# A change to a kernel

A Trainium2 kernel in raw Bass. Each change is traced through the code before it is run; then its result is given, and at the end why.

## The inputs

The reference program's inputs, by name, type and shape:

~~~text
x: float32 [8, 2048, 128]
adj: float32 [8, 2048, 2048]
L0_gnn_W: float32 [128, 128]
L0_gnn_b: float32 [128]
L1_gnn_WQ: float32 [128, 128]
L1_gnn_WK: float32 [128, 128]
L1_gnn_p: float32 [128]
L2_gnn_weight: float32 [128, 128]
L2_gnn_bias: float32 [128]
L3_gnn_W: float32 [128, 128]
L3_gnn_b: float32 [128]
~~~

## The kernel

This version passes the check below. Parts that the changes do not touch are left out, as marked.

~~~python
import concourse.bass as bass
from concourse import mybir
from contextlib import ExitStack
import numpy as np
F32 = mybir.dt.float32
F16 = mybir.dt.float16
BF16 = mybir.dt.bfloat16
I32 = mybir.dt.int32
ALU = mybir.AluOpType
ACT = mybir.ActivationFunctionType
AX = mybir.AxisListType
P = 128
BANK = 512
QUAD = 32
# ... lines 15 to 19 left out
NORM_BOUND = 1.01 * P
def halves(words):
    return words.bitcast(F16).rearrange("p (n e) -> p n e", e=2)
def build(nc, x, adj, w0, b0, wq, wk, p, w2, b2, w3, b3, out):
    B, N, D = x.shape
    T = N // P
    CHUNKS = N // BANK
    PER = BANK // P
    STEPS = T // PER
    GROUPS = QUAD
# ... lines 30 to 35 left out
    RANK = [KIND[:g].count(KIND[g]) for g in range(GROUPS)]
    assert N_OF["A"] == N_ACT
    RING = 2
    assert N_OF["A"] % RING == 0 and N_OF["D"] % RING == 0
    HALF = N // 2
    HALF_TILES = T // 2
    UNITS = 2 * T
    PIECES = 4
    RAWS = 4
    AHEAD = 1
    PLACES = T * GROUPS
# ... lines 47 to 60 stand in the diff
    q_kept = nc.dram_tensor("q_kept", (B, P, N), F32, kind="Internal").ap()
    q_pair_kept = nc.dram_tensor("q_pair_kept", (B, P, N), F32, kind="Internal").ap()
    k_kept = nc.dram_tensor("k_kept", (B * T, P, P), F32, kind="Internal").ap()
    k_pair_kept = nc.dram_tensor("k_pair_kept", (B * T, P, P), F32, kind="Internal").ap()
    with ExitStack() as ctx:
        def sb(name, shape, dt=F32):
            return ctx.enter_context(nc.sbuf_tensor(name, shape, dt))
        def sem(name):
            return ctx.enter_context(nc.semaphore(name))
        big = sb("big", [P, 8 * RING, N])
        ring = {"D": big[:, 0:4 * RING, :], "A": big[:, 4 * RING:8 * RING, :]}
        q_bufs = [sb(f"q_f32_{i}", [P, N]) for i in range(2)]
        pair_bufs = [sb(f"q_pair_{i}", [P, N]) for i in range(2)]
# ... lines 74 to 85 stand in the diff
        def q_of(b):
# ... lines 87 to 96 stand in the diff
            return raw(c)[:, 0:BANK]
        def q_new(c):
            return raw(c)[:, BANK:2 * BANK]
# ... lines 100 to 127 left out
        first = sb("first", [P, 10])
# ... lines 129 to 140 left out
        score = ctx.enter_context(nc.psum_tensor("score", [P, CHUNKS, BANK], F32))
        turn = [ctx.enter_context(nc.psum_tensor(f"turn{i}", [P, BANK], F32)) for i in range(2)]
        acc = [ctx.enter_context(nc.psum_tensor(f"acc{i}", [P, BANK], F32)) for i in range(2)]
# ... lines 144 to 160 left out
        raw_abs_summed = sem("raw_abs_summed")
# ... lines 162 to 169 left out
        gx_loaded = [sem(f"gx{s}_loaded") for s in range(STEPS)]
# ... lines 171 to 175 left out
        layer_projected = sem("layer_projected")
        layer_summed = sem("layer_summed")
# ... lines 178 to 181 left out
        layer_output = sem("layer_output")
        out_stored = sem("out_stored")
# ... lines 184 to 188 left out
        pair_stored = sem("pair_stored")
# ... lines 190 to 196 stand in the diff
        scores_read = sem("scores_read")
# ... lines 198 to 204 left out
        acc_free = sem("acc_free")
# ... lines 206 to 218 left out
        MULTIPLY_AT = {10: 0, 14: 1, 18: 2, 23: 3}
# ... lines 220 to 224 left out
        def has_pool_row(c, t):
# ... lines 226 to 243 stand in the diff
        OPENING, FIRST, LAST, CLOSING = -2, -1, B - 2, B - 1
        def one_of(c, *which):
            return c in which
        def block_of(c, t):
            return c * T + (T + t)
        def layer_of(c, name):
            if one_of(c, OPENING):
                return 0
            if one_of(c, CLOSING):
                return {"layer2": 3 * B - 2, "layer3": 3 * B - 1}[name]
            return c * 3 + {"layer2": 2, "layer3": 3, "layer0": 4}[name]
        def step_of(c, name, s):
            return layer_of(c, name) * STEPS + s
        def piece_of(c, name, s, i, more=0):
            return layer_of(c, name) * (STEPS * T) + (s * T + i + more)
# ... lines 259 to 276 stand in the diff
            return k // len(SLOTS) * GROUPS + EVICT[SLOTS[k % len(SLOTS)]]
        def sum_place(u):
            k = 2 * u
            return k // len(SLOTS) * GROUPS + SUM_UNIT[SLOTS[k % len(SLOTS)]]
        def units_where(c, holds):
            if one_of(c, OPENING, LAST, CLOSING):
                return []
            return [u for u in range(UNITS) if holds(u)]
        def turn_uses(c):
            uses = []
            for place in range(PLACES):
                for k in range(2):
                    uses += [("unit", u, k) for u in units_where(c, lambda u: slot_place(2 * u + k) == place)]
# ... lines 290 to 296 left out
        def turn_use(c, use):
# ... lines 298 to 302 left out
            opened += len(USES[FIRST])
            if one_of(c, CLOSING):
                return opened + (B - 2) * len(USES[MIDDLE]) + len(USES[LAST]) + USES[CLOSING][use]
            return c * len(USES[MIDDLE]) + (opened + USES[kind_of(c)][use])
        def weight_use(m, cc):
# ... lines 308 to 313 stand in the diff
            if one_of(c, FIRST):
                return 2
            if one_of(c, CLOSING):
                return 2 * B
            return c * 2 + {"layer2": 3, "layer0": 4}[name]
# ... lines 319 to 336 left out
        def _(sp):
# ... lines 338 to 345 left out
            nodes = x.rearrange("b (t p) f -> b p t f", p=P)
            x2_nodes = x2_kept.rearrange("(b t) p f -> b p t f", t=T)
# ... lines 348 to 353 left out
            def store_turned(b, u, src):
                first = b * (STEPS * T) + (u // 2 // PER * T + u % 2 * HALF_TILES)
                cols = slice(u // 2 % PER * P, (u // 2 % PER + 1) * P)
                return sp.dma_start(turned_rows[:, bass.ds(first, HALF_TILES), cols], src)
            def load_raw(c, u):
# ... lines 359 to 367 left out
                else:
                    sp.wait_ge(turn_full[1], turn_use(c, ("unit", u - 1, 1)) + 1)
                    sp.wait_ge(raw_summed, unit_of(b, u))
                    sp.wait_ge(raw_abs_summed, unit_of(b, u))
                sp.dma_start(raw(c), half_rows(b, u)).then_inc(raw_loaded, 16)
            def load_piece(c, name, s, i):
# ... lines 374 to 380 stand in the diff
                sp.wait_ge(k_stored, qk_step(c + 1, t // PER) * 16 + 16)
                sp.wait_ge(pair_stored, split_of(c + 1, t // PER, 1) * 16 + 16)
                n = block_of(c, t)
                if not one_of(c, FIRST) or t > 1:
                    for kind in "AD":
                        sp.wait_ge(rows_ready[kind], (c * T + (T + t - 1)) * N_OF[kind])
                    done = pool_rows(c, t - 1) if t > 0 else pool_rows(c - 1, T - 1)
                    if done > 0:
                        sp.wait_ge(pool_row_ready, done)
                    done = sum_rows(c, t - 1) if t > 0 else sum_rows(c - 1, T - 1)
                    if done > 0:
                        sp.wait_ge(pool_sum_row_ready, done)
                sp.dma_start(k_cols[:, t % 2, :], k_kept[n]).then_inc(k_loaded[t % 2], 16)
                sp.dma_start(k_pair_cols[:, t % 2, :], k_pair_kept[n]).then_inc(k_loaded[t % 2], 16)
# ... lines 395 to 420 stand in the diff
            def store_qk(c, place):
                b = c + 2
                for s in qk_at(c, place, "q_store"):
                    sp.wait_ge(turn_free[1], turn_use(c, ("q", s)) + 1 + AHEAD)
                    sp.dma_start(q_kept[b, :, s * BANK:(s + 1) * BANK], q_new(c)).then_inc(q_stored, 16)
                for s in qk_at(c, place, "k_store"):
                    sp.wait_ge(turn_free[1], turn_use(c, ("k", s)) + 1 + AHEAD)
# ... lines 428 to 439 left out
            def side(c, place):
                for u in units_where(c, lambda u: evict_place(2 * u + 1) + 1 == place):
                    sp.wait_ge(turn_free[1], turn_use(c, ("unit", u, 1)) + 1 + AHEAD)
                    store_turned(c + 2, u, stage(c).rearrange("p (m n) -> p m n", n=P)).then_inc(turned_stored, 16)
                for u in units_where(c, lambda u: u + 1 < UNITS and slot_place(2 * u + 1) + 1 == place):
# ... lines 445 to 478 stand in the diff
                            sp.dma_start(diag[:], diagonals[c + 2], allow_slow_non_contiguous=True) \
# ... lines 480 to 520 left out
            for k in range(2):
                sp.wait_ge(turn_free[k], UNITS + AHEAD)
            for m in range(T):
                sp.dma_start(turned_rows[:, m:STEPS * T:T, :], big[:, m, :].rearrange("p (s n) -> p s n", n=BANK)) \
# ... lines 525 to 531 stand in the diff
            for c in range(B - 2):
# ... lines 533 to 537 left out
            sp.wait_ge(out_stored, B * STEPS * 16 + AHEAD)
        @block.gpsimd
        def _(pool):
# ... lines 541 to 558 left out
            def row(c, t):
                g, u = POOL_ROW
                n = block_of(c, t)
                pool.wait_ge(scores_read, block_of(c, t) * CHUNKS + 1)
                pool.wait_ge(q_pair_loaded, (c + 2) * 16)
                pool.wait_ge(k_loaded[t % 2], (c + 1) * (T // 2 * 32) + (t // 2 * 32 + 32))
                pool.wait_ge(rows_used["D"], n * N_OF["D"] + (RANK[g] + 1))
                pool.tensor_scalar(ring["D"][:, RANK[g] % RING * 4 + u, :], pairs_of(c + 1), 3.0e38,
# ... lines 567 to 573 stand in the diff
                pool.wait_ge(q_pair_loaded, (c + 2) * 16)
                pool.wait_ge(k_loaded[t % 2], (c + 1) * (T // 2 * 32) + (t // 2 * 32 + 32))
                pool.wait_ge(rows_used["D"], n * N_OF["D"] + (RANK[g] + 1))
                pool.tensor_scalar(ring["D"][:, RANK[g] % RING * 4 + u, :], pairs_of(c + 1), 3.0e38,
# ... lines 578 to 582 left out
            def degree_roots(c):
                pool.wait_ge(degrees_ready, c + 3)
                if not one_of(c, OPENING):
# ... lines 586 to 588 left out
            def keep_roots(c):
# ... lines 590 to 596 stand in the diff
                        hold_roots(c)
                    if not one_of(c, LAST, CLOSING):
                        degree_roots(c)
                if place == KEEP_AT and not one_of(c, OPENING, CLOSING):
                    keep_roots(c)
            def attention(c):
                for place in range(PLACES):
# ... lines 604 to 610 stand in the diff
                    side(c, place)
            for place in range(PLACES):
                side(OPENING, place)
            attention(FIRST)
# ... lines 615 to 621 left out
        def _(act):
# ... lines 623 to 637 left out
            def copy_unit(c, u, k):
                if k == 0:
                    if u == 0:
                        act.wait_ge(pair_stored, split_of(c + 1, STEPS, 0) * 16)
                    else:
                        act.wait_ge(turned_stored, unit_of(c + 1, u) * 16)
                act.wait_ge(turn_full[1], turn_use(c, ("unit", u, k)) + 1)
                nc.scalar.activation(stage(c)[:, k * BANK:(k + 1) * BANK], turn[1][:], ACT.Copy).then_inc(turn_free[1], 1)
            def sum_unit(c, u):
# ... lines 647 to 668 stand in the diff
                b = c + 2
                for s in qk_at(c, place, "copy"):
# ... lines 671 to 673 left out
                    act.wait_ge(turn_full[1], turn_use(c, ("turn", s)) + 1)
                    nc.scalar.activation(x1_turned(c), turn[1][:], ACT.Copy).then_inc(turn_free[1], 1)
# ... lines 676 to 683 left out
                for i, what in enumerate(("q_high", "k_high")):
                    for s in qk_at(c, place, what):
                        if s + i > 0:
                            act.wait_ge(pair_stored, split_of(b, s, i) * 16)
                        elif not one_of(c, OPENING):
                            act.wait_ge(turned_stored, unit_of(c + 1, UNITS) * 16)
                        act.wait_ge(high_ready, split_of(b, s, i) + 1)
                        nc.scalar.activation(halves(pair_new(c))[:, :, 1], high(c), ACT.Copy, scale=(1.0, -1.0)[i]) \
                            .then_inc(high_written, 1)
            def side(c, place):
                for k in range(2):
                    for u in units_where(c, lambda u: evict_place(2 * u + k) == place):
# ... lines 696 to 702 stand in the diff
                act.wait_ge(neg_max_ready, n)
                nc.scalar.activation(att[:], att[:], ACT.Exp, bias=neg_max[:], accum_out=row_sum[:]).then_inc(exp_ready, 1)
            def copy_weights(m, cc):
                act.wait_ge(turn_full[0], weight_use(m, cc) + 1)
                nc.scalar.activation(att_turned[:, cc % 2, :], turn[0][:], ACT.Copy).then_inc(turn_free[0], 1)
            def attention(c):
                for place in range(PLACES):
# ... lines 710 to 715 left out
                    if KIND[g] == "A":
# ... lines 717 to 724 left out
                        for u in range(P // QUAD):
# ... lines 726 to 729 left out
                            ins = nc.scalar.activation(ring["A"][:, RANK[g] % RING * 4 + u, :], q_of(c + 1), ACT.Relu,
# ... lines 731 to 746 left out
        def _(dve):
# ... lines 748 to 761 left out
            for i in range(2):
                ins = nc.vector.tensor_scalar(norm2[:, i:i + 1], acc[i][:, 0:1], NORM_BOUND, None, ALU.mult)
# ... lines 764 to 806 left out
            def scale_nodes(c, name, s):
                if name == "layer3":
                    dve.wait_ge(layer_output, step_of(c, "layer2", s) + 1)
                else:
                    dve.wait_ge(gx_loaded[s], gx_loads(c, name) * 16)
                if name == "layer0":
                    dve.wait_ge(roots_ready, 3 if one_of(c, OPENING) else roots_before(c) + 4)
                else:
                    dve.wait_ge(roots_ready, roots_before(LAST) + 2 if one_of(c, CLOSING) else roots_before(c))
                if not one_of(c, OPENING):
                    dve.wait_ge(piece_used, piece_of(c, name, 0, 0, AHEAD))
# ... lines 818 to 839 stand in the diff
                        ins.then_inc(sum_begun, 1)
                ins.then_inc(layer_summed, 1)
                dve.wait_ge(layer_summed, n)
                for j in range(PER):
                    ins = nc.vector.bn_stats(stats[:, j, :], gx[:, s * PER + j, :])
                ins.then_inc(stats_ready, 1)
                dve.wait_ge(stats_ready, n)
                if n > 1:
                    dve.wait_ge(layer_output, n - 1)
                for j in range(PER):
                    ins = nc.vector.bn_aggr(moments[:, j, :], stats[:, j, :])
# ... lines 851 to 856 stand in the diff
                                                  ALU.subtract, ALU.mult)
                ins.then_inc(layer_output, 1)
# ... lines 859 to 873 left out
                nc.vector.tensor_tensor(low, (src, high(c))[i], (high(c), src)[i], ALU.subtract).then_inc(low_written, 1)
# ... lines 875 to 887 stand in the diff
                for i, what in enumerate(("q_split", "k_split")):
                    for s in qk_at(c, place, what):
                        split(c, s, i)
            def mask(n):
                dve.wait_ge(mask_loaded, n * 16 + 16)
                nc.vector.tensor_scalar(att[:], att[:], 0.0, NEG_INF, ALU.is_le, ALU.mult).then_inc(mask_ready, 1)
# ... lines 894 to 906 left out
            def norm_inputs(m, b, t):
                dve.wait_ge(exp_ready, m + 1)
                nc.vector.reciprocal(row_inv[:], row_sum[:]).then_inc(row_inv_ready, 1)
                dve.wait_ge(row_inv_ready, m + 1)
# ... lines 911 to 917 stand in the diff
                dve.wait_ge(att_output, m + AHEAD)
                nc.vector.bn_aggr(att_mom[:], att_stats[:]).then_inc(att_moments_ready, 1)
            def att_out(m, t):
                dve.wait_ge(att_rstd_ready, m + 1)
                nc.vector.tensor_scalar(att_pre[:, t % 2, :], att_pre[:, t % 2, :],
                                        att_mom[:, 0:1], att_rstd[:], ALU.subtract, ALU.mult).then_inc(att_output, 1)
            def attention(c):
                for place in range(PLACES):
# ... lines 926 to 943 left out
                    if KIND[g] == "D":
                        if RANK[g] == 0:
                            if t == 0:
                                dve.wait_ge(q_pair_loaded, (c + 2) * 16)
                                if one_of(c, FIRST):
                                    dve.wait_ge(first_turned_stored, T * 16)
                                    dve.wait_ge(piece_used, STEPS * T + AHEAD)
                            dve.wait_ge(k_loaded[t % 2], (c + 1) * (T // 2 * 32) + (t // 2 * 32 + 32))
                        dve.wait_ge(rows_used["D"], n * N_OF["D"] + (RANK[g] + 1))
                        for u in range(P // QUAD):
                            if before and u > 0 and (g, u) == masked_at(t):
# ... lines 955 to 961 stand in the diff
                                                          None, ALU.max)
                        ins.then_inc(rows_ready["D"], 1)
# ... lines 964 to 977 left out
        def _(pe):
# ... lines 979 to 993 left out
            for i in range(2):
                ins = nc.tensor.matmul(acc[i][:, 0:2], squares[:, i, :], ones, start=True, stop=True)
            ins.then_inc(norms_ready, 1)
            pe.wait_ge(scale_ready, 1)
            def turn_four(k, src):
                for j in range(PER):
                    ins = nc.tensor.transpose(turn[k][:, j * P:(j + 1) * P], src(j), ident[:])
                ins.then_inc(turn_full[k], 1)
# ... lines 1002 to 1006 left out
            def turn_unit(c, u, k):
                if k == 0:
                    pe.wait_ge(raw_loaded, unit_of(c + 1, u) * 16 + 16)
                pe.wait_ge(turn_free[1], turn_use(c, ("unit", u, k)) + AHEAD)
                turn_four(1, lambda j: raw(c)[:, (k * PER + j) * P:(k * PER + j + 1) * P])
            def add_piece(c, name, s, i):
# ... lines 1013 to 1018 stand in the diff
                    for k in range(2):
                        pe.wait_ge(turn_free[k], UNITS + AHEAD)
                    turned = big[:, i, s * BANK:(s + 1) * BANK]
                else:
                    pe.wait_ge(piece_loaded[i % PIECES], (layer_of(c, name) - 1) * (STEPS * T // PIECES * 16) +
                               (s * (T // PIECES) + i // PIECES + 1) * 16)
                    turned = piece[:, i % PIECES, :]
                nc.tensor.matmul(acc[1][:], scaled(c)[:, i, :], turned, start=(i == 0), stop=(i == T - 1)) \
                    .then_inc(piece_used, 1)
            def add_self(c, name, s):
                pe.wait_ge(gs_ready, layer_of(c, name) * STEPS + s + 1)
                for j in range(PER):
                    nc.tensor.matmul(acc[1][:, j * P:(j + 1) * P], scaled(c)[:, s * PER + j, :], ident[:], start=False, stop=False)
# ... lines 1032 to 1052 stand in the diff
                        nc.tensor.matmul(turn[1][:], w_sb[name][:], x1_turned(c), start=True, stop=True) \
                            .then_inc(turn_full[1], 1)
            def side(c, place):
# ... lines 1056 to 1082 stand in the diff
            def score_rows(c, t, g):
# ... lines 1084 to 1090 stand in the diff
                if lent:
                    pe.wait_ge(lent_row_ready, lent_before(c, t, g) + 1)
                for cc in range(CHUNKS):
                    if g == 0:
                        pe.wait_ge(scores_read, n * CHUNKS + (cc + 1))
                    for part in range(2 if kind == "D" or lent else 1):
                        for u in range(P // QUAD):
# ... lines 1098 to 1103 left out
                            ins = nc.tensor.matmul(score[QUAD * u:QUAD * (u + 1), cc, :],
# ... lines 1105 to 1111 left out
            def attention(c):
                for place in range(PLACES):
                    t, g = divmod(place, GROUPS)
                    before = t > 0 or not one_of(c, FIRST)
                    m = c * T + (T + t - 1)
                    if before and g in TURN_AT:
                        if TURN_AT[g] == 0:
                            pe.wait_ge(exp_ready, m + 1)
# ... lines 1120 to 1127 stand in the diff
                first_unit(u)
            for place in range(PLACES):
                side(OPENING, place)
            attention(FIRST)
# ... lines 1132 to 1163 left out
~~~

## The check

Each version is built for the chip and then run in the instruction-level simulator with its race detector on. The run must end, and the outputs must be finite and agree with the reference within bounds. A version can fail by a data race, a semaphore race, a deadlock, NaN or inf, wrong values, a read of memory that it has not written, or a refusal by the build. The simulator fills memory that was never written with NaN and refuses most reads of bytes that still belong to an earlier tile. The race detector takes semaphore waits and drains, with what follows from them, as order. Queue order serves between TensorE's matmuls and transposes, except in the row-tile case below; on another engine it does not order a compute instruction's write after an earlier compute instruction's read, whatever the distance. It also counts as data races, when nothing orders them, two engines on one PSUM bank and 32-partition quadrant, reads included; two matmuls from different row tiles of one tiling mode into one bank and quadrant; and two Pool instructions in which different Q7 cores both read or both write the same 16 partitions, the cores being counted from each operand's start partition. A wait on an engine's compute instruction covers its earlier compute instructions. Most reads of SBUF or PSUM bytes last written under another tensor's name are refused, padding included.

## Change 1, to the kernel above

~~~diff
--- before.py
+++ after.py
@@ -47,14 +47,46 @@
     SLOTS = [0, 6, 10, 14, 18, 23, 28]
     EVICT = {0: 4, 6: 9, 10: 13, 14: 17, 18: 22, 23: 27, 28: 31}
     SUM_UNIT = {0: 3, 6: 8, 10: 12, 14: 16, 18: 21, 23: 25, 28: 33}
-    BLOCK = {"layer2": 2, "layer3": 6, "layer0": 10}
-    PIECES_AT = {-4: [0, 1, 2], 0: [3, 4, 5], 1: [6], 4: [7], 10: [8, 9], 14: [10], 18: [11], 23: [12, 13, 14, 15]}
-    SELF_AT, TURNED_AT, PROJECT_AT, SUM_AT, ROOT_AT, NORM_OUT_AT, STORE_AT = 18, 28, 28, 31, 33, 40, 41
-    SCALE_AT = {"layer2": [-25, -20, -15, -10], "layer3": [-5, -3, -1, 11], "layer0": [-5, -3, -1, 16]}
-    BIAS_AT, FIRST_LOAD_AT = 20, -8
-    QK = {"turn": 46, "copy": 49, "q": 50, "q_out": 54, "k": 55, "q_store": 56, "q_split": 58, "k_out": 59,
-          "q_high": 61, "k_store": 61, "q_pair_store": 62, "k_split": 76, "k_high": 78, "k_pair_store": 79}
-    X1_AT, X2_AT, X0_AT = 28, 34, 45
+    LAYERS = ("layer2", "layer3", "layer0")
+    STEP_END = {"layer2": [70, 106, 142, 174], "layer3": [210, 247, 279, 316], "layer0": [352, 384, 422, 454]}
+    FIRST_PIECE_AT = 38
+    ALL_SLOTS = [t * GROUPS + at for t in range(T) for at in SLOTS]
+    ENDS = [STEP_END[name][s] for name in LAYERS for s in range(STEPS)]
+    assert all(end in ALL_SLOTS for end in ENDS)
+    def slots_of(k):
+        first = FIRST_PIECE_AT if k == 0 else ENDS[k - 1] + 4
+        return [at for at in ALL_SLOTS if first <= at < ENDS[k]]
+    PIECE_PLACE = {(name, s): [slots_of(n * STEPS + s)[i * len(slots_of(n * STEPS + s)) // T] for i in range(T)]
+                   for n, name in enumerate(LAYERS) for s in range(STEPS)}
+    def slot_from(place):
+        return min(at for at in ALL_SLOTS if at >= place)
+    def sum_offset(end):
+        return 4 if end % GROUPS == 0 else 3
+    SUM_PLACE = {(name, s): STEP_END[name][s] + sum_offset(STEP_END[name][s]) for name in LAYERS for s in range(STEPS)}
+    ROOT_AFTER, NORM_OUT_AFTER, STORE_AFTER, X0_AFTER, BIAS_BEFORE, LOAD_BEFORE = 5, 12, 13, 17, 8, 4
+    SCALE_PLACE = {"layer2": [31, 33, 35, 37],
+                   "layer3": [STEP_END["layer2"][-1] + at for at in (-1, 1, 3, 15)],
+                   "layer0": [STEP_END["layer3"][-1] + at for at in (-1, 1, 3, 20)]}
+    LOAD_PLACE = {"layer2": FIRST_PIECE_AT - 8, "layer3": STEP_END["layer2"][-1] - LOAD_BEFORE,
+                  "layer0": STEP_END["layer3"][-1] - LOAD_BEFORE}
+    def qk_places(s):
+        at = {"turn": slot_from(STEP_END["layer0"][s] + 17)}
+        at["copy"] = at["turn"] + 3
+        at["q"] = slot_from(at["turn"] + 4)
+        at["q_out"] = at["q"] + 4
+        at["k"] = slot_from(at["q"] + 4)
+        at["k_out"] = at["k"] + 4
+        at["q_store"] = at["q_out"] + 2
+        at["q_split"] = at["q_out"] + 4
+        at["k_store"] = at["k_out"] + 2
+        at["q_high"] = at["q_split"] + 3
+        at["q_pair_store"] = at["q_high"] + 1
+        at["k_split"] = at["q_pair_store"] + (4 if s == STEPS - 1 else 14)
+        at["k_high"] = at["k_split"] + 2
+        at["k_pair_store"] = at["k_high"] + 1
+        return at
+    QK = [qk_places(s) for s in range(STEPS)]
+    X2_AT, X2_LAST_AT = 28, 34
     DIAG_AT, DEGREE_AT, DIS_AT, KEEP_AT = 9 * GROUPS - 16, 9 * GROUPS + 8, 9 * GROUPS + 9, 11 * GROUPS + 9
     adj_turned = nc.dram_tensor("adj_turned", (B * STEPS * T, P, BANK), F32, kind="Internal").ap()
     x2_kept = nc.dram_tensor("x2_kept", (B * T, P, D), F32, kind="Internal").ap()
@@ -74,12 +106,12 @@
         k_cols = sb("k_cols", [P, 2, P])
         k_pair_cols = sb("k_pair_cols", [P, 2, P])
         att = sb("att", [P, N])
-        x1 = sb("x1", [P, T, D])
-        gx = sb("gx", [P, T, D])
+        nodes_bufs = [sb(f"nodes_{i}", [P, T, D]) for i in range(2)]
         piece = sb("piece", [P, PIECES, BANK])
         att_turned = sb("att_turned", [P, 2, BANK])
         y_turned = sb("y_turned", [P, BANK])
-        unread = y_turned[:].bitcast(BF16)
+        unread = sb("unread", [P, HALF // 32], BF16)
+        unread_over = unread[:].rearrange("p (a n) -> p a n", a=1).broadcast_to([P, 32, HALF // 32])
         ident = sb("ident", [P, P])
         w_sb = {n: sb("w_" + n, [P, P]) for n in ("layer0", "q", "k", "layer2", "layer3")}
         bias = {n: sb("bias_" + n, [P, P]) for n in ("layer0", "layer2", "layer3")}
@@ -87,10 +119,14 @@
             return q_bufs[b % 2][:]
         def pairs_of(b):
             return pair_bufs[b % 2][:]
+        def nodes_of(b):
+            return nodes_bufs[b % 2]
         def scaled(c):
             return q_bufs[c % 2][:].rearrange("p (t f) -> p t f", f=D)
         def raw(c):
             return pair_bufs[c % 2][:, 0:HALF]
+        def raw_parts(c):
+            return raw(c).rearrange("p (a n) -> p a n", a=32)
         def stage(c):
             return pair_bufs[c % 2][:, HALF:N]
         def x1_turned(c):
@@ -190,7 +226,6 @@
         q_loaded = sem("q_loaded")
         q_pair_loaded = sem("q_pair_loaded")
         k_loaded = [sem(f"k{i}_loaded") for i in range(2)]
-        x1_ready = sem("x1_ready")
         x2_stored = [sem(f"x2_{i}_stored") for i in range(2)]
         rows_ready = {"D": sem("vector_rows_ready"), "A": sem("scalar_rows_ready")}
         rows_used = {"D": sem("vector_rows_used"), "A": sem("scalar_rows_used")}
@@ -226,18 +261,20 @@
             return t > 0 or not one_of(c, FIRST)
         def pool_rows(c, t):
             return max(c * T + (T + t - 1), 0)
-        SUM_ROW = (30, 3)
+        SUM_ROW_PART = 3
         def sums_at(c, t):
-            return steps_at(c, t * GROUPS + SUM_AT, SUM_AT)
+            return [(name, s) for name in side_layers(c) for s in range(STEPS) if SUM_PLACE[name, s] // GROUPS == t]
         def has_sum_row(c, t):
             return len(sums_at(c, t)) > 0
+        def sum_row_group(c, t):
+            return [SUM_PLACE[step] % GROUPS - 1 for step in sums_at(c, t)]
         def sum_rows(c, t):
             return sum(has_sum_row(a, k) for a in range(FIRST, c + 1) for k in range(T) if a < c or k < t)
         LENT_ROWS = [(18, 3), (7, 3)]
         def lent_rows(c, t):
             if not units_where(c, lambda u: slot_place(2 * u) // GROUPS == t):
                 return []
-            return LENT_ROWS[:1 if steps_at(c, t * GROUPS + SELF_AT, SELF_AT) else 2]
+            return LENT_ROWS[:1 if has_sum_row(c, t) else 2]
         def lent_before(c, t, g):
             return sum(len(lent_rows(a, k)) for a in range(FIRST, c + 1) for k in range(T) if a < c or k < t) + \
                 sum(h < g for h, _ in lent_rows(c, t))
@@ -259,18 +296,15 @@
         def side_layers(c):
             return (["layer2", "layer3"] if not one_of(c, OPENING, FIRST) else []) + \
                 (["layer0"] if not one_of(c, LAST, CLOSING) else [])
-        def start_of(name, s):
-            return (BLOCK[name] + s) * GROUPS
-        def steps_at(c, place, at):
-            return [(name, s) for name in side_layers(c) for s in range(STEPS) if place == start_of(name, s) + at]
-        def steps_turned(c, place):
-            done = [step_of(c, name, s) + 1 for name in side_layers(c) for s in range(STEPS)
-                    if start_of(name, s) + TURNED_AT < place]
-            return max(done, default=None)
+        def steps_at(c, place, after):
+            return [(name, s) for name in side_layers(c) for s in range(STEPS) if place == STEP_END[name][s] + after]
+        def pieces_at(c, place):
+            return [(name, s, i) for name in side_layers(c) for s in range(STEPS) for i in range(T)
+                    if PIECE_PLACE[name, s][i] == place]
         def qk_at(c, place, what):
             if one_of(c, LAST, CLOSING):
                 return []
-            return [s for s in range(STEPS) if place == start_of("layer0", s) + QK[what]]
+            return [s for s in range(STEPS) if place == QK[s][what]]
         def slot_place(k):
             return k // len(SLOTS) * GROUPS + SLOTS[k % len(SLOTS)]
         def evict_place(k):
@@ -308,6 +342,10 @@
             return m * CHUNKS + (UNITS + cc)
         def unit_of(b, u):
             return b * UNITS + u
+        def batch_of(c, name):
+            return {"layer2": c, "layer3": c, "layer0": c + 2}[name]
+        def layer_acc(c):
+            return acc[0 if one_of(c, OPENING, CLOSING) else 1]
         def gx_loads(c, name):
             if one_of(c, OPENING):
                 return 1
@@ -374,7 +412,7 @@
                 n = piece_of(c, name, s, i)
                 if n >= STEPS * T + PIECES:
                     sp.wait_ge(piece_used, piece_of(c, name, s, i, 1 - PIECES + AHEAD))
-                b = {"layer2": c, "layer3": c, "layer0": c + 2}[name]
+                b = batch_of(c, name)
                 sp.dma_start(piece[:, i % PIECES, :], adj_turned[b * (STEPS * T) + (s * T + i)]) \
                     .then_inc(piece_loaded[i % PIECES], 16)
             def load_k(c, t):
@@ -395,26 +433,14 @@
             def load_x0(c, s):
                 if not one_of(c, OPENING, FIRST):
                     sp.wait_ge(out_stored, (c * STEPS + s + 1) * 16 + AHEAD)
-                if not one_of(c, OPENING):
-                    sp.wait_ge(x1_ready, (c + 2) * 16)
-                sp.dma_start(gx[:, s * PER:(s + 1) * PER, :], nodes[c + 2, :, s * PER:(s + 1) * PER, :]) \
+                sp.dma_start(nodes_of(c)[:, s * PER:(s + 1) * PER, :], nodes[c + 2, :, s * PER:(s + 1) * PER, :]) \
                     .then_inc(gx_loaded[s], 16)
-            def load_x2(c):
+            def load_x2(c, s):
+                sp.wait_ge(acc_free, block_of(c, 0) + AHEAD)
                 for i in range(2):
-                    sp.wait_ge(x2_stored[i], (c + 1) * (T // 2 * 16) + AHEAD)
-                if one_of(c, CLOSING):
-                    sp.wait_ge(out_stored, c * (STEPS * 16) + AHEAD)
-                else:
-                    sp.wait_ge(x1_ready, (c + 2) * 16)
-                for s in range(STEPS):
-                    sp.dma_start(gx[:, s * PER:(s + 1) * PER, :], x2_nodes[c, :, s * PER:(s + 1) * PER, :]) \
-                        .then_inc(gx_loaded[s], 16)
-            def keep_x1(c):
-                sp.wait_ge(layer_output, step_of(OPENING, "layer0", STEPS) if one_of(c, FIRST) else
-                           c * (3 * STEPS) + 2 * STEPS)
-                if not one_of(c, FIRST):
-                    sp.wait_ge(acc_free, block_of(c, 0) + AHEAD)
-                sp.dma_start(x1[:], gx[:]).then_inc(x1_ready, 16)
+                    sp.wait_ge(x2_stored[i], c * (T // 2 * 16) + ((s + 1) * PER // 2 * 16 + AHEAD))
+                sp.dma_start(nodes_of(c)[:, s * PER:(s + 1) * PER, :], x2_nodes[c, :, s * PER:(s + 1) * PER, :]) \
+                    .then_inc(gx_loaded[s], 16)
             def store_x2(m, t):
                 sp.wait_ge(att_output, m + 1 + AHEAD)
                 sp.dma_start(x2_kept[m], att_pre[:, t % 2, :]).then_inc(x2_stored[t % 2], 16)
@@ -445,34 +471,31 @@
                     load_raw(c, u + 1)
                 if place == 0 and not one_of(c, OPENING, LAST, CLOSING):
                     load_raw(c, 0)
-                for name, s in steps_at(c, place, FIRST_LOAD_AT):
-                    if s == 0 and not one_of(c, OPENING):
+                for name in side_layers(c):
+                    if place == LOAD_PLACE[name] and not one_of(c, OPENING):
                         if name == "layer0":
                             sp.wait_ge(turned_stored, (c + 2) * (UNITS * 16))
                         elif c == 0:
                             sp.wait_ge(first_turned_stored, T * 16)
                         for i in range(PIECES):
                             load_piece(c, name, 0, i)
-                for at in PIECES_AT:
-                    for name, s in steps_at(c, place, at):
-                        for i in PIECES_AT[at]:
-                            i += PIECES
-                            if s + i // T < STEPS and not one_of(c, OPENING):
-                                load_piece(c, name, s + i // T, i % T)
-                for name, s in steps_at(c, place, STORE_AT):
+                for name, s, i in pieces_at(c, place):
+                    i += PIECES
+                    if s + i // T < STEPS and not one_of(c, OPENING):
+                        load_piece(c, name, s + i // T, i % T)
+                for name, s in steps_at(c, place, STORE_AFTER):
                     if name == "layer3":
                         sp.wait_ge(layer_output, step_of(c, "layer3", s) + 1)
                         sp.dma_start(out[c, s * BANK:(s + 1) * BANK, :].rearrange("(t p) f -> p t f", p=P),
-                                     gx[:, s * PER:(s + 1) * PER, :]).then_inc(out_stored, 16)
+                                     nodes_of(c)[:, s * PER:(s + 1) * PER, :]).then_inc(out_stored, 16)
                 if "layer2" in side_layers(c):
-                    if place == X1_AT and not one_of(c, CLOSING):
-                        keep_x1(c)
-                    if place == X2_AT:
-                        load_x2(c)
+                    for s in range(STEPS):
+                        if place == (X2_LAST_AT if s == STEPS - 1 else X2_AT):
+                            load_x2(c, s)
                 if "layer0" in side_layers(c):
                     if not one_of(c, OPENING):
                         for s in range(STEPS):
-                            if place == start_of("layer3", s) + X0_AT:
+                            if place == STEP_END["layer3"][s] + X0_AFTER:
                                 load_x0(c, s)
                         if place == DIAG_AT:
                             sp.wait_ge(degrees_ready, c + 2)
@@ -525,7 +548,6 @@
                     .then_inc(first_turned_stored, 16)
             for place in range(PLACES):
                 side(OPENING, place)
-            keep_x1(FIRST)
             load_k(FIRST, 0)
             load_q(FIRST)
             attention(FIRST)
@@ -567,7 +589,7 @@
                                    k_pair_cols[:, t % 2, QUAD * u + g:QUAD * u + g + 1], ALU.min, ALU.max) \
                     .then_inc(pool_row_ready, 1)
             def sum_row(c, t):
-                g, u = SUM_ROW
+                g, u = sum_row_group(c, t)[0], SUM_ROW_PART
                 n = block_of(c, t)
                 for name, s in sums_at(c, t):
                     pool.wait_ge(sum_begun, step_of(c, name, s) + 1)
@@ -590,7 +612,7 @@
                 pool.wait_ge(roots_ready, roots_before(c) + (1 if one_of(c, LAST) else 4))
                 pool.tensor_copy(dis_use[:], dis_hold[:]).then_inc(roots_ready, 1)
             def side(c, place):
-                for name, s in steps_at(c, place, ROOT_AT):
+                for name, s in steps_at(c, place, ROOT_AFTER):
                     layer_root(c, name, s)
                 if place == DIS_AT:
                     if not one_of(c, OPENING, CLOSING):
@@ -604,7 +626,7 @@
                     t, g = divmod(place, GROUPS)
                     if g == POOL_ROW[0] and has_pool_row(c, t):
                         row(c, t)
-                    if g == SUM_ROW[0] and has_sum_row(c, t):
+                    if g in sum_row_group(c, t):
                         sum_row(c, t)
                     if g == NORM_AT and (t > 0 or not one_of(c, FIRST)):
                         att_root(c * T + (T + t - 1))
@@ -647,22 +669,16 @@
                 act.wait_ge(raw_loaded, unit_of(c + 1, u) * 16 + 16)
                 if u == 0:
                     act.wait_ge(degrees_ready, c + 2)
-                turned_steps = steps_turned(c, sum_place(u))
-                if turned_steps is not None:
-                    act.wait_ge(layer_projected, turned_steps)
                 act.wait_ge(raw_abs_summed, unit_of(c + 2, u))
-                nc.scalar.activation(unread, raw(c), ACT.Copy,
+                nc.scalar.activation(unread_over, raw_parts(c), ACT.Copy,
                                      accum_out=deg_part[:, u % 2, u // 2:u // 2 + 1]).then_inc(raw_summed, 1)
                 act.wait_ge(raw_summed, unit_of(c + 2, u) + 1)
-                nc.scalar.activation(unread, raw(c), ACT.Abs,
+                nc.scalar.activation(unread_over, raw_parts(c), ACT.Abs,
                                      accum_out=abs_part[:, u % 2, u // 2:u // 2 + 1]).then_inc(raw_abs_summed, 1)
             def turn_layer(c, name, s):
                 n = step_of(c, name, s)
                 if n > 0:
                     act.wait_ge(layer_projected, n)
-                summed = units_where(c, lambda u: sum_place(u) < start_of(name, s) + TURNED_AT)
-                if summed:
-                    act.wait_ge(raw_abs_summed, unit_of(c + 2, max(summed)) + 1)
                 act.wait_ge(piece_used, piece_of(c, name, s, T, AHEAD))
                 nc.scalar.activation(y_turned[:], acc[1][:], ACT.Copy).then_inc(layer_turned, 1)
             def queries_keys(c, place):
@@ -696,7 +712,7 @@
                         copy_unit(c, u, k)
                 for u in units_where(c, lambda u: sum_place(u) == place):
                     sum_unit(c, u)
-                for name, s in steps_at(c, place, TURNED_AT):
+                for name, s in steps_at(c, place, 0):
                     turn_layer(c, name, s)
                 queries_keys(c, place)
             def exponentials(n):
@@ -818,22 +834,25 @@
                 if name == "layer2":
                     dve.wait_ge(rows_ready["A"], (c + 1) * (T * N_OF["A"]))
                 tiles = slice(s * PER, (s + 1) * PER)
+                gx = nodes_of(batch_of(c, name))
                 nc.vector.tensor_tensor(scaled(c)[:, tiles, :], gx[:, tiles, :],
                                         dis[name][:, tiles].unsqueeze(2).broadcast_to([P, PER, D]), ALU.mult) \
                     .then_inc(gs_ready, 1)
             def add_bias(c, name, s):
                 dve.wait_ge(gs_ready, layer_of(c, name) * STEPS + STEPS)
                 tiles = slice(s * PER, (s + 1) * PER)
+                gx = nodes_of(batch_of(c, name))
                 nc.vector.tensor_tensor(gx[:, tiles, :], gx[:, tiles, :],
                                         bias[name][:].rearrange("p (a f) -> p a f", a=1).broadcast_to([P, PER, D]),
                                         ALU.add).then_inc(biased, 1)
             def sum_layer(c, name, s):
                 n = step_of(c, name, s) + 1
+                gx = nodes_of(batch_of(c, name))
                 dve.wait_ge(biased, n)
                 dve.wait_ge(layer_projected, n)
                 for j in range(PER):
                     t = s * PER + j
-                    ins = nc.vector.scalar_tensor_tensor(out=gx[:, t, :], in0=acc[0][:, j * P:(j + 1) * P],
+                    ins = nc.vector.scalar_tensor_tensor(out=gx[:, t, :], in0=layer_acc(c)[:, j * P:(j + 1) * P],
                                                          scalar=dis[name][:, t:t + 1], in1=gx[:, t, :],
                                                          op0=ALU.mult, op1=ALU.add)
                     if j == 0:
@@ -851,6 +870,7 @@
                 ins.then_inc(moments_ready, 1)
             def norm_layer(c, name, s):
                 dve.wait_ge(rstd_ready, step_of(c, name, s) + 1)
+                gx = nodes_of(batch_of(c, name))
                 for j in range(PER):
                     t = s * PER + j
                     ins = nc.vector.tensor_scalar(gx[:, t, :], gx[:, t, :], moments[:, j, 0:1], rstd[:, j:j + 1],
@@ -875,13 +895,13 @@
             def side(c, place):
                 for name in side_layers(c):
                     for s in range(STEPS):
-                        if place == start_of(name, 0) + SCALE_AT[name][s]:
+                        if place == SCALE_PLACE[name][s]:
                             scale_nodes(c, name, s)
-                for name, s in steps_at(c, place, BIAS_AT):
+                for name, s in steps_at(c, place, -BIAS_BEFORE):
                     add_bias(c, name, s)
-                for name, s in steps_at(c, place, SUM_AT):
+                for name, s in [step for step in SUM_PLACE if SUM_PLACE[step] == place and step[0] in side_layers(c)]:
                     sum_layer(c, name, s)
-                for name, s in steps_at(c, place, NORM_OUT_AT):
+                for name, s in steps_at(c, place, NORM_OUT_AFTER):
                     norm_layer(c, name, s)
                 if place == DEGREE_AT and not one_of(c, LAST, CLOSING):
                     degrees(c)
@@ -911,7 +931,7 @@
                 dve.wait_ge(x2_stored[t % 2], b * (T // 2 * 16) + (t // 2 * 16 + AHEAD))
                 dve.wait_ge(acc_full, m + 1)
                 nc.vector.scalar_tensor_tensor(out=att_pre[:, t % 2, :], in0=acc[0][:, 0:D], scalar=row_inv[:],
-                                               in1=x1[:, t, :], op0=ALU.mult, op1=ALU.add).then_inc(acc_free, 1)
+                                               in1=nodes_of(b)[:, t, :], op0=ALU.mult, op1=ALU.add).then_inc(acc_free, 1)
                 dve.wait_ge(acc_free, m + 1 + AHEAD)
                 nc.vector.bn_stats(att_stats[:], att_pre[:, t % 2, :]).then_inc(att_stats_ready, 1)
                 dve.wait_ge(att_stats_ready, m + 1)
@@ -955,7 +975,7 @@
                                 masked_scores(n)
                             if (g, u) == POOL_ROW and has_pool_row(c, t):
                                 continue
-                            if (g, u) == SUM_ROW and has_sum_row(c, t):
+                            if u == SUM_ROW_PART and g in sum_row_group(c, t):
                                 continue
                             ins = nc.vector.tensor_scalar(ring["D"][:, RANK[g] % RING * 4 + u, :], pairs_of(c + 1),
                                                           k_pair_cols[:, t % 2, QUAD * u + g:QUAD * u + g + 1],
@@ -1013,6 +1033,8 @@
                 n = piece_of(c, name, s, i)
                 if i == 0:
                     pe.wait_ge(layer_turned, step_of(c, name, s) + AHEAD)
+                    if not one_of(c, OPENING) and (not one_of(c, CLOSING) or (name, s) == ("layer2", 0)):
+                        pe.wait_ge(layer_summed, step_of(c, name, s))
                 if s == 0 and i % PER == 0:
                     pe.wait_ge(gs_ready, layer_of(c, name) * STEPS + i // PER + 1)
                 if one_of(c, OPENING):
@@ -1032,21 +1054,19 @@
             def project(c, name, s):
                 pe.wait_ge(layer_turned, step_of(c, name, s) + 1 + AHEAD)
                 n = step_of(c, name, s)
-                if n > 0:
+                if one_of(c, OPENING, CLOSING) and n > 0:
                     pe.wait_ge(layer_summed, n)
                 if one_of(c, CLOSING):
                     pe.wait_ge(acc_free, B * T + AHEAD)
-                elif not one_of(c, OPENING):
-                    pe.wait_ge(acc_free, block_of(c, BLOCK[name] + s) + AHEAD)
                 for j in range(PER):
-                    ins = nc.tensor.matmul(acc[0][:, j * P:(j + 1) * P], y_turned[:, j * P:(j + 1) * P], w_sb[name][:],
-                                           start=True, stop=True)
+                    ins = nc.tensor.matmul(layer_acc(c)[:, j * P:(j + 1) * P], y_turned[:, j * P:(j + 1) * P],
+                                           w_sb[name][:], start=True, stop=True)
                 ins.then_inc(layer_projected, 1)
             def queries_keys(c, place):
                 for s in qk_at(c, place, "turn"):
                     pe.wait_ge(layer_output, step_of(c, "layer0", s) + 1)
                     pe.wait_ge(turn_free[1], turn_use(c, ("turn", s)) + AHEAD)
-                    turn_four(1, lambda j: gx[:, s * PER + j, :])
+                    turn_four(1, lambda j: nodes_of(c)[:, s * PER + j, :])
                 for name in ("q", "k"):
                     for s in qk_at(c, place, name):
                         pe.wait_ge(turn_free[1], turn_use(c, (name, s)) + AHEAD)
@@ -1056,27 +1076,23 @@
                 for k in range(2):
                     for u in units_where(c, lambda u: slot_place(2 * u + k) == place):
                         turn_unit(c, u, k)
-                for name, s in steps_at(c, place, PROJECT_AT):
+                for name, s in steps_at(c, place, 0):
                     project(c, name, s)
                 queries_keys(c, place)
-                for name, s in steps_at(c, place, SELF_AT):
-                    if name != "layer3":
+                for name, s, i in pieces_at(c, place):
+                    if i == T - PER + 1 and name != "layer3":
                         add_self(c, name, s)
-                for at in PIECES_AT:
-                    for name, s in steps_at(c, place, at):
-                        for i in PIECES_AT[at]:
-                            add_piece(c, name, s, i)
+                    add_piece(c, name, s, i)
             def turn_weights(m, cc):
                 pe.wait_ge(turn_free[0], weight_use(m, cc) + AHEAD)
                 turn_four(0, lambda j: att[:, (cc * PER + j) * P:(cc * PER + j + 1) * P])
-            def weigh(m, cc, steps=None):
+            def weigh(m, cc):
                 pe.wait_ge(turn_free[0], weight_use(m, cc) + 1 + AHEAD)
                 if cc == 0:
                     pe.wait_ge(acc_free, m + AHEAD)
-                    if steps is not None:
-                        pe.wait_ge(layer_summed, steps)
                 for j in range(PER):
-                    ins = nc.tensor.matmul(acc[0][:, 0:D], att_turned[:, cc % 2, j * P:(j + 1) * P], x1[:, cc * PER + j, :],
+                    ins = nc.tensor.matmul(acc[0][:, 0:D], att_turned[:, cc % 2, j * P:(j + 1) * P],
+                                           nodes_of(m // T)[:, cc * PER + j, :],
                                            start=(cc == 0 and j == 0), stop=(cc == CHUNKS - 1 and j == PER - 1))
                 if cc == CHUNKS - 1:
                     ins.then_inc(acc_full, 1)
@@ -1084,7 +1100,7 @@
                 kind, n = KIND[g], block_of(c, t)
                 if g == POOL_ROW[0] and has_pool_row(c, t):
                     pe.wait_ge(pool_row_ready, pool_rows(c, t) + 1)
-                if g == SUM_ROW[0] and has_sum_row(c, t):
+                if g in sum_row_group(c, t):
                     pe.wait_ge(pool_sum_row_ready, sum_rows(c, t) + 1)
                 pe.wait_ge(rows_ready[kind], n * N_OF[kind] + (RANK[g] + 1))
                 lent = [u for h, u in lent_rows(c, t) if h == g]
@@ -1120,8 +1136,8 @@
                         turn_weights(m, TURN_AT[g])
                     if before and g in MULTIPLY_AT:
                         if t == 1 and MULTIPLY_AT[g] == 0:
-                            pe.wait_ge(x1_ready, (c + 2) * 16)
-                        weigh(m, MULTIPLY_AT[g], steps_turned(c, place))
+                            pe.wait_ge(layer_output, step_of(c - 1, "layer0", STEPS))
+                        weigh(m, MULTIPLY_AT[g])
                     side(c, place)
                     score_rows(c, t, g)
             for u in range(UNITS):
~~~

### Trace

**Step 1. Hunks in order.**
- Schedule tables: `BLOCK`, `PIECES_AT` and the rest become `STEP_END`, `PIECE_PLACE`, `SUM_PLACE`, `SCALE_PLACE`, `LOAD_PLACE` and per-step `QK`.
- SBUF: `x1` and `gx` become `nodes_bufs[2]`. `unread` becomes its own small tile, viewed by `unread_over` with a step-0 dim.
- Semaphore `x1_ready` goes. The sum row moves from group 30 to a per-step group. `lent_rows` changes its test.
- New helpers `pieces_at`, `batch_of`, `layer_acc`. Middle stages project into `acc[1]`.
- SP: `load_x0`, `load_x2(c, s)`, `keep_x1` removed, new places.
- Pool: sum row group, root place. ACT: dump operand, two waits removed.
- DVE: nodes buffer, `layer_acc`.
- PE: a `layer_summed` wait in `add_piece`, waits changed in `project` and `weigh`, self and piece order.

**Step 2. Sizes and slots.** Eight PSUM banks (CHUNKS + 4) and the places fit N=2048, T=16, STEPS=4, PER=4, 512 places. ENDS mod 32 are 6, 10, 14, 14, 18, 23, 23, 28, 0, 0, 6, 6, all in `SLOTS`, so the assert holds. The first window (38 to 70) has 7 slots: 38, 42, 46, 50, 55, 60, 64. Piece 15 takes index 15*7//16 = 6, place 64, before 70. The window 146 to 170 has 6 slots, and piece 15 falls at 170, before 174. Each piece has exactly one place, in rising order.

**Step 3. `acc[1]` reuse.** Does a piece overwrite a projection before DVE reads it? The order is: pieces; ACT copies after `piece_used`; `project` waits `layer_turned, step+1+AHEAD` and writes `acc[1]`; DVE waits `layer_projected, n`; the next step's i=0 waits `layer_summed, step_of(c, name, s)`. FIRST waits for 4, the opening's four sums. CLOSING's first piece waits (3B-2)*4, all of LAST's sums. Later CLOSING steps project into `acc[0]`, where `project` itself waits for `layer_summed`. Each hand-over of the bank has a wait, so no bank conflict remains here.

**Step 4. `acc[0]`.** The waits removed from `weigh` and `project` protected `acc[0]` against attention. Middle projections no longer use that bank. The opening's sums of `acc[0]` precede FIRST's first weigh through `layer_output >= step_of(OPENING, "layer0", 4)` = 4. CLOSING keeps `acc_free, B * T + AHEAD`.

**Step 5. Does PE stall in a cycle?** PE at 74 needs DVE's sum at 73, which needs PE's projection at 70. For END 352 the sum is at 356 and the next slot at 358. PE's row 72 waits for Pool's sum row, which waits `sum_begun` from DVE at 73; DVE needs only PE work from earlier places. That is the old relation (project 28, row 30, sum 31). The order holds.

**Step 6. Sum row groups.** SUM_PLACE values are 73, 109, 145, 177, 213, 250, 282, 319, 356, 388, 425, 457, each in a different block. The groups are 8, 12, 16, 16, 20, 25, 25, 30, 3, 3, 8, 8. The Pool row writes `ring["D"]`, so these groups must be of kind D and must not clash with `POOL_ROW`. `KIND` and `POOL_ROW` are in left-out lines. DVE skips the same `(g, 3)`, and PE waits under the same test. `NORM_AT` is also unseen; a cycle with `att_root` in the blocks with group 25 cannot be excluded from the print.

**Step 7. Nodes, parity.** `m // T` at t=0 is batch c, and afterwards c+1. Layers of stage c use `nodes_of(c)`; `layer0` is batch c+2, the same buffer. Does the x2 load overwrite x1 still being read? `load_x2` waits `acc_free` >= (c+1)*16+1, meaning block (c+1)*16-1 has had its residual read; that DVE read itself waited for `acc_full`, after PE's reads. This closes it.

**Step 8. `x2_stored` partial waits.** s=0 waits c*128+33 on each parity. Could a later store's partial increments meet it? DVE waits for tile t's store before writing `att_pre` for t+2, and SP stores t+2 only after `att_output`. Stores on one semaphore are therefore serial. s=3 waits c*128+129, the old full value.

**Step 9. Loads against scaling.** s=0..2 are loaded at SP place 28 and scaled at DVE 31 to 35; s=3 is loaded at 34 and scaled at 37. DVE at 31 needs the last `norm_inputs` issued earlier in its queue. The last weigh is at 23; the exact DVE place is left out. A place from 24 to 30 works for s=0.

**Step 10. x0 and out.** `layer3` step s: norm at END+12, store at +13, `load_x0` at +17 after `out_stored` >= (c*4+s+1)*16+1. One store at a time is in flight before that wait. The scale of s=3 at 336 follows the load at 333, and piece 12, which needs it, is at 343. CLOSING loads into the buffer last stored in stage B-3, whose stores `load_x0(B-3)` already awaited; LAST uses the other buffer.

**Step 11. Scaled operand.** `layer3` scales at 173, 175, 177, 189, after `piece_used` covers all of layer2; `add_self` precedes piece 13 on PE, so it is covered too. Biases at 202 and 344 follow the last scales at 189 and 336 and wait `gs_ready`. Self is added between start and stop.

**Step 12. Piece loads.** `layer3` first loads sit at 170, before SP handles pieces 14 and 15 there; those data were issued at earlier pieces 10 and 11. PE reaches 170 without those new loads. `layer0` loads at 312 wait for all `turned_stored`; the last unit slot is 288, stored at 293.

**Step 13. Query and key places.** s=0: turn 370, copy 373, q 375, q_out 379, k 380, k_out 384, k_split 401, next turn 402, next copy 405. s=2: k_split 470, k_high 472, pair store 473, against s=3 turn 471 and copy 474. s=3 ends at 495, as before. For s=2 and 3, q_out and k share a place: PE waits for ACT's release, while ACT needs from PE only the earlier q matmul. No cycle.

**Step 14. ACT dump.** `unread_over` and `raw_parts` are both [P, 32, 32]. Step 0 repeats writes inside one instruction; the Trainium skill does not say that ACT refuses it. Successive dumps wait on `raw_summed` and `raw_abs_summed`. With no alias to `y_turned`, the removed waits guarded nothing else. Whether unseen opening code uses `unread` at full width is not printed. SBUF grows by only a small tile; the full total cannot be formed.

**Step 15. Weighing.** No printed line leaves an unordered access or a cycle. The riskiest new access is PE's next piece in `acc[1]` while DVE sums it; `pe.wait_ge(layer_summed, step_of(c, name, s))` closes it. The remaining risk lies in unseen group kinds and norm places, and in the step-0 output. The forecast is a pass.

Verdict before the run: it passes the check (chance of passing: 70 in 100).

### Result

The version was refused by the build.

~~~text
AssertionError: Activation output 0 (unread): the access pattern [[32, 128], [0, 32], [1, 32]] ([step, count] pairs, steps in elements) names some elements more than once. No semaphore wait can go between two writes of one instruction, and bass does not define which of them stays (an accumulating DMA loses additions). Name each element once, or split the instruction into several, each waiting for the one before to complete.
  line 753, in _: attention(FIRST)
  line 731, in attention: side(c, place)
  line 714, in side: sum_unit(c, u)
  line 673, in sum_unit: nc.scalar.activation(unread_over, raw_parts(c), ACT.Copy,
~~~

## Trying a fix

Step 14 saw the repeated output of `unread_over` but took it as allowed. The message's `[0, 32]` is the `broadcast_to([P, 32, HALF // 32])` over the 32-element tile, used by both activations of `sum_unit`; a distinct-element dump free until `copy_unit` is needed.

~~~diff
--- before.py
+++ after.py
@@ -111,6 +111,4 @@
         att_turned = sb("att_turned", [P, 2, BANK])
         y_turned = sb("y_turned", [P, BANK])
-        unread = sb("unread", [P, HALF // 32], BF16)
-        unread_over = unread[:].rearrange("p (a n) -> p a n", a=1).broadcast_to([P, 32, HALF // 32])
         ident = sb("ident", [P, P])
         w_sb = {n: sb("w_" + n, [P, P]) for n in ("layer0", "q", "k", "layer2", "layer3")}
@@ -126,8 +124,8 @@
         def raw(c):
             return pair_bufs[c % 2][:, 0:HALF]
-        def raw_parts(c):
-            return raw(c).rearrange("p (a n) -> p a n", a=32)
         def stage(c):
             return pair_bufs[c % 2][:, HALF:N]
+        def unread(c):
+            return stage(c)[:, BANK:2 * BANK].bitcast(BF16)
         def x1_turned(c):
             return raw(c)[:, 0:BANK]
@@ -664,4 +662,6 @@
                     else:
                         act.wait_ge(turned_stored, unit_of(c + 1, u) * 16)
+                else:
+                    act.wait_ge(raw_abs_summed, unit_of(c + 2, u) + 1)
                 act.wait_ge(turn_full[1], turn_use(c, ("unit", u, k)) + 1)
                 nc.scalar.activation(stage(c)[:, k * BANK:(k + 1) * BANK], turn[1][:], ACT.Copy).then_inc(turn_free[1], 1)
@@ -670,9 +670,12 @@
                 if u == 0:
                     act.wait_ge(degrees_ready, c + 2)
+                    act.wait_ge(pair_stored, split_of(c + 1, STEPS, 0) * 16)
+                else:
+                    act.wait_ge(turned_stored, unit_of(c + 1, u) * 16)
                 act.wait_ge(raw_abs_summed, unit_of(c + 2, u))
-                nc.scalar.activation(unread_over, raw_parts(c), ACT.Copy,
+                nc.scalar.activation(unread(c), raw(c), ACT.Copy,
                                      accum_out=deg_part[:, u % 2, u // 2:u // 2 + 1]).then_inc(raw_summed, 1)
                 act.wait_ge(raw_summed, unit_of(c + 2, u) + 1)
-                nc.scalar.activation(unread_over, raw_parts(c), ACT.Abs,
+                nc.scalar.activation(unread(c), raw(c), ACT.Abs,
                                      accum_out=abs_part[:, u % 2, u // 2:u // 2 + 1]).then_inc(raw_abs_summed, 1)
             def turn_layer(c, name, s):
~~~

The second half of `stage(c)` holds 512 words, exactly 1024 BF16 elements, each named once. It is free from the previous unit's store until the k=1 copy; the added waits order both ends, and every sum place precedes that copy. SBUF shrinks by 64 bytes a partition. The risks are an unseen user of that half before unit 0, and a schedule or race fault that the build refusal hid. Chance of passing: 70 in 100.

The patched version passed the check.

The run confirms that the build takes the new dump and that its waits pass the race check; the patched version was not run on a chip. The patch cures the fault and keeps the dump off `y_turned`. It gives up the separate tile and ties each sum after unit 0 to the previous unit's store. That nothing else uses the half before unit 0 rests partly on left-out waits of `load_raw`.

## Why change 1 failed

The rule comes from the message: an instruction's output must name each element once, because no wait can stand between two writes of one instruction. It holds for a dump that nobody reads. The DMA page of the Trainium skill warns likewise of a DMA destination with a step of 0 and a count above 1. Before the change `unread` was `y_turned[:].bitcast(BF16)`, 1024 distinct elements, and waits on `layer_projected` and `raw_abs_summed` guarded the shared bytes.

On a chip. The build refuses this version, so no program exists and nothing reaches a chip.

The trace in hindsight. Step 14 went wrong in taking the step-0 output as allowed. It noted that writes repeat inside one instruction, but it went on to check only the order between successive dumps. The printed `.broadcast_to([P, 32, HALF // 32])` used as an output, beside the DMA page's warning on a destination that names an element more than once, showed the hazard; that page lets only a source repeat.

Step 15 listed "the step-0 output" as remaining risk and still forecast a pass.

Step 14 also called the SBUF total impossible to form. The patched version needs no room for a dump: it reuses the half of `stage(c)` that stands idle between one unit's store and the next unit's second copy.

To carry over. When a change gives an instruction's output a new view, list the view's step and count pairs and see that no element is named twice: a step of 0 with a count above 1 in an output names elements more than once, and this builder refuses it for an activation even if nobody reads the result.
